# Reordering of the attention prologue of each batch (value products, first scores, rope products and their banks) and later slots for the next batch's input norm

A Trainium2 kernel in raw Bass, reviewed for correctness before it was run.

## The reference

~~~python
import numpy as np
import jax
import jax.numpy as jnp
def _softmax(x, axis=-1):
    return jax.nn.softmax(x, axis=axis)
def _gelu(x):
    return jax.nn.gelu(x, approximate=True)
def _silu(x):
    return jax.nn.silu(x)
def _sigmoid(x):
    return jax.nn.sigmoid(x)
def _layernorm(x, axis=-1, eps=1e-05):
    m = jnp.mean(x, axis=axis, keepdims=True)
    v = jnp.var(x, axis=axis, keepdims=True)
    return (x - m) / jnp.sqrt(v + eps)
def _scatter_add(tgt, idx, src, axis=0):
    return tgt.at[idx].add(src)
def _segment_sum(src, seg, n):
    return jax.ops.segment_sum(src, seg, n)
kernel_name = 'mk_seq_preln_d1_jaxref_r8_d9fec9'
def setup_inputs(seed: int=0):
    np.random.seed(seed)
    _w = jnp.asarray
    def _L0_attn_setup():
        import jax, jax.numpy as jnp
        import numpy as np
        import math
        B, L, F, N, EXP = (2, 128, 128, 16, 1)
        FI = int(F * EXP)
        ND = math.ceil(F / 16)
        EPS = 1e-05
        def _lin_init(k, o, i):
            s = 1.0 / np.sqrt(i)
            kw, kb = jax.random.split(k)
            W = jax.random.uniform(kw, (o, i), jnp.float32, -s, s)
            b = jax.random.uniform(kb, (o,), jnp.float32, -s, s)
            return (W, b)
        def _norm(x, axes):
            mu = x.mean(axes, keepdims=True)
            var = ((x - mu) ** 2).mean(axes, keepdims=True)
            return (x - mu) * jax.lax.rsqrt(var + EPS)
        key = jax.random.key(seed)
        ks = jax.random.split(key, 10)
        w_in, b_in = _lin_init(ks[0], FI, F)
        cs = 1.0 / np.sqrt(FI * 3)
        conv_w = jax.random.uniform(ks[1], (FI, FI, 3), jnp.float32, -cs, cs)
        conv_b = jax.random.uniform(ks[2], (FI,), jnp.float32, -cs, cs)
        A_log = jnp.log(jnp.tile(jnp.arange(1, N + 1, dtype=jnp.float32)[None, :], (FI, 1)))
        D = jnp.ones((FI,), jnp.float32)
        w_B, b_B = _lin_init(ks[3], N, FI)
        w_C, b_C = _lin_init(ks[4], N, FI)
        w_d1, b_d1 = _lin_init(ks[5], ND, FI)
        w_d2, b_d2 = _lin_init(ks[6], FI, ND)
        w_out, b_out = _lin_init(ks[7], F, FI)
        x = jax.random.normal(ks[8], (B, L, F), jnp.float32)
        return dict(x=x, w_in=w_in, b_in=b_in, conv_w=conv_w, conv_b=conv_b, A_log=A_log, D=D, w_B=w_B, b_B=b_B, w_C=w_C, b_C=b_C, w_d1=w_d1, b_d1=b_d1, w_d2=w_d2, b_d2=b_d2, w_out=w_out, b_out=b_out)
    _L0_attn_in = _L0_attn_setup()
    def _L0_ffn_setup():
        import jax, jax.numpy as jnp
        import numpy as np
        B, S, D = (2, 128, 128)
        H, HD = (16, 64)
        E_R = 31
        K_ACT = 3
        INTER = 128
        EPS = 1e-05
        BASE = 10000.0
        def _rmsnorm(x, gamma):
            rms = jnp.sqrt(jnp.mean(x * x, axis=-1, keepdims=True) + EPS)
            return x / rms * gamma
        def _rope(x, theta):
            seq = x.shape[2]
            angles = jnp.arange(seq, dtype=theta.dtype)[:, None] * theta
            cos = jnp.cos(angles)[None, None]
            sin = jnp.sin(angles)[None, None]
            x1, x2 = (x[..., 0::2], x[..., 1::2])
            return jnp.concatenate([x1 * cos - x2 * sin, x1 * sin + x2 * cos], axis=-1)
        def _forward(x, theta, gamma1, gamma2, q_w, q_b, k_w, k_b, v_w, v_b, o_w, o_b, router_w, router_b, sh_w1, sh_b1, sh_w2, sh_b2, re_w1, re_b1, re_w2, re_b2):
            b, s, d = x.shape
            xn = _rmsnorm(x, gamma1)
            q = (xn @ q_w + q_b).reshape(b, s, H, HD).transpose(0, 2, 1, 3)
            k = (xn @ k_w + k_b).reshape(b, s, H, HD).transpose(0, 2, 1, 3)
            v = (xn @ v_w + v_b).reshape(b, s, H, HD).transpose(0, 2, 1, 3)
            q = _rope(q, theta)
            k = _rope(k, theta)
            scale = 1.0 / np.sqrt(HD)
            scores = jnp.einsum('bhqd,bhkd->bhqk', q, k) * scale
            causal = jnp.tril(jnp.ones((s, s), dtype=bool))
            scores = jnp.where(causal, scores, -jnp.inf)
            attn = jax.nn.softmax(scores, axis=-1)
            ctx = jnp.einsum('bhqk,bhkd->bhqd', attn, v)
            ctx = ctx.transpose(0, 2, 1, 3).reshape(b, s, H * HD)
            attn_out = ctx @ o_w + o_b + xn
            an = _rmsnorm(attn_out, gamma2)
            shared = jax.nn.gelu(an @ sh_w1 + sh_b1, approximate=False) @ sh_w2 + sh_b2
            logits = an @ router_w + router_b
            aff = jax.nn.softmax(logits, axis=-1)
            topv, topi = jax.lax.top_k(aff, K_ACT)
            gates = jnp.sum(jax.nn.one_hot(topi, E_R, dtype=aff.dtype) * topv[..., None], axis=-2)
            h = jax.nn.gelu(jnp.einsum('bsd,edh->besh', an, re_w1) + re_b1[None, :, None, :], approximate=False)
            routed = jnp.einsum('bse,besh,ehd->bsd', gates, h, re_w2) + jnp.einsum('bse,ed->bsd', gates, re_b2)
            return shared + routed + an + attn_out
        key = jax.random.key(seed)
        ks = jax.random.split(key, 24)
        s = 0.02
        theta = BASE ** (-jnp.arange(HD // 2, dtype=jnp.float32) * 2.0 / HD)
        inp = {'x': jax.random.normal(ks[0], (B, S, D), jnp.float32), 'positions': jnp.arange(S, dtype=jnp.int32), 'theta': theta, 'gamma1': jnp.ones((D,), jnp.float32), 'gamma2': jnp.ones((D,), jnp.float32), 'q_w': jax.random.normal(ks[1], (D, H * HD), jnp.float32) * s, 'q_b': jnp.zeros((H * HD,), jnp.float32), 'k_w': jax.random.normal(ks[2], (D, H * HD), jnp.float32) * s, 'k_b': jnp.zeros((H * HD,), jnp.float32), 'v_w': jax.random.normal(ks[3], (D, H * HD), jnp.float32) * s, 'v_b': jnp.zeros((H * HD,), jnp.float32), 'o_w': jax.random.normal(ks[4], (H * HD, D), jnp.float32) * s, 'o_b': jnp.zeros((D,), jnp.float32), 'router_w': jax.random.normal(ks[5], (D, E_R), jnp.float32) * s, 'router_b': jnp.zeros((E_R,), jnp.float32), 'sh_w1': jax.random.normal(ks[6], (D, INTER), jnp.float32) * s, 'sh_b1': jnp.zeros((INTER,), jnp.float32), 'sh_w2': jax.random.normal(ks[7], (INTER, D), jnp.float32) * s, 'sh_b2': jnp.zeros((D,), jnp.float32), 're_w1': jax.random.normal(ks[8], (E_R, D, INTER), jnp.float32) * s, 're_b1': jnp.zeros((E_R, INTER), jnp.float32), 're_w2': jax.random.normal(ks[9], (E_R, INTER, D), jnp.float32) * s, 're_b2': jnp.zeros((E_R, D), jnp.float32)}
        return inp
    _L0_ffn_in = _L0_ffn_setup()
    _d = {'L0_attn_x': _L0_attn_in['x'], 'L0_attn_w_in': _L0_attn_in['w_in'], 'L0_attn_b_in': _L0_attn_in['b_in'], 'L0_attn_conv_w': _L0_attn_in['conv_w'], 'L0_attn_conv_b': _L0_attn_in['conv_b'], 'L0_attn_A_log': _L0_attn_in['A_log'], 'L0_attn_D': _L0_attn_in['D'], 'L0_attn_w_B': _L0_attn_in['w_B'], 'L0_attn_b_B': _L0_attn_in['b_B'], 'L0_attn_w_C': _L0_attn_in['w_C'], 'L0_attn_b_C': _L0_attn_in['b_C'], 'L0_attn_w_d1': _L0_attn_in['w_d1'], 'L0_attn_b_d1': _L0_attn_in['b_d1'], 'L0_attn_w_d2': _L0_attn_in['w_d2'], 'L0_attn_b_d2': _L0_attn_in['b_d2'], 'L0_attn_w_out': _L0_attn_in['w_out'], 'L0_attn_b_out': _L0_attn_in['b_out'], 'L0_ffn_positions': _L0_ffn_in['positions'], 'L0_ffn_theta': _L0_ffn_in['theta'], 'L0_ffn_gamma1': _L0_ffn_in['gamma1'], 'L0_ffn_gamma2': _L0_ffn_in['gamma2'], 'L0_ffn_q_w': _L0_ffn_in['q_w'], 'L0_ffn_q_b': _L0_ffn_in['q_b'], 'L0_ffn_k_w': _L0_ffn_in['k_w'], 'L0_ffn_k_b': _L0_ffn_in['k_b'], 'L0_ffn_v_w': _L0_ffn_in['v_w'], 'L0_ffn_v_b': _L0_ffn_in['v_b'], 'L0_ffn_o_w': _L0_ffn_in['o_w'], 'L0_ffn_o_b': _L0_ffn_in['o_b'], 'L0_ffn_router_w': _L0_ffn_in['router_w'], 'L0_ffn_router_b': _L0_ffn_in['router_b'], 'L0_ffn_sh_w1': _L0_ffn_in['sh_w1'], 'L0_ffn_sh_b1': _L0_ffn_in['sh_b1'], 'L0_ffn_sh_w2': _L0_ffn_in['sh_w2'], 'L0_ffn_sh_b2': _L0_ffn_in['sh_b2'], 'L0_ffn_re_w1': _L0_ffn_in['re_w1'], 'L0_ffn_re_b1': _L0_ffn_in['re_b1'], 'L0_ffn_re_w2': _L0_ffn_in['re_w2'], 'L0_ffn_re_b2': _L0_ffn_in['re_b2']}
    _x0 = _d['L0_attn_x']
    _d['L0_attn_x'] = jax.random.normal(jax.random.fold_in(jax.random.key(seed), 1), (4, 1024, 128), dtype=_x0.dtype)
    del _x0
    return _d
def reference(L0_attn_x, L0_attn_w_in, L0_attn_b_in, L0_attn_conv_w, L0_attn_conv_b, L0_attn_A_log, L0_attn_D, L0_attn_w_B, L0_attn_b_B, L0_attn_w_C, L0_attn_b_C, L0_attn_w_d1, L0_attn_b_d1, L0_attn_w_d2, L0_attn_b_d2, L0_attn_w_out, L0_attn_b_out, L0_ffn_positions, L0_ffn_theta, L0_ffn_gamma1, L0_ffn_gamma2, L0_ffn_q_w, L0_ffn_q_b, L0_ffn_k_w, L0_ffn_k_b, L0_ffn_v_w, L0_ffn_v_b, L0_ffn_o_w, L0_ffn_o_b, L0_ffn_router_w, L0_ffn_router_b, L0_ffn_sh_w1, L0_ffn_sh_b1, L0_ffn_sh_w2, L0_ffn_sh_b2, L0_ffn_re_w1, L0_ffn_re_b1, L0_ffn_re_w2, L0_ffn_re_b2):
    def _L0_attn_ref(x, w_in, b_in, conv_w, conv_b, A_log, D, w_B, b_B, w_C, b_C, w_d1, b_d1, w_d2, b_d2, w_out, b_out):
        import jax, jax.numpy as jnp
        import numpy as np
        import math
        B, L, F, N, EXP = (2, 128, 128, 16, 1)
        FI = int(F * EXP)
        ND = math.ceil(F / 16)
        EPS = 1e-05
        def _lin_init(k, o, i):
            s = 1.0 / np.sqrt(i)
            kw, kb = jax.random.split(k)
            W = jax.random.uniform(kw, (o, i), jnp.float32, -s, s)
            b = jax.random.uniform(kb, (o,), jnp.float32, -s, s)
            return (W, b)
        def _norm(x, axes):
            mu = x.mean(axes, keepdims=True)
            var = ((x - mu) ** 2).mean(axes, keepdims=True)
            return (x - mu) * jax.lax.rsqrt(var + EPS)
        x0 = x
        h = _norm(x, (1, 2)) @ w_in.T + b_in
        h0 = h
        hc = jnp.transpose(h, (0, 2, 1))
        hc = jax.lax.conv_general_dilated(hc, conv_w, (1,), [(1, 1)], dimension_numbers=('NCH', 'OIH', 'NCH'))
        hc = hc + conv_b[None, :, None]
        hc = jax.nn.silu(_norm(hc, (2,)))
        h = jnp.transpose(hc, (0, 2, 1))
        A = jnp.exp(A_log)
        Bm = h @ w_B.T + b_B
        Cm = h @ w_C.T + b_C
        Delta = jax.nn.softplus((h @ w_d1.T + b_d1) @ w_d2.T + b_d2)
        A_bar = jnp.exp(-Delta[..., None] * A)
        BX = (Delta * h)[..., None] * Bm[:, :, None, :]
        def comb(c1, c2):
            a1, b1 = c1
            a2, b2 = c2
            return (a1 * a2, a2 * b1 + b2)
        _, states = jax.lax.associative_scan(comb, (A_bar, BX), axis=1)
        y = jnp.einsum('blfn,bln->blf', states, Cm) + D * h
        g = y * jax.nn.silu(h0)
        out = _norm(g, (2,)) @ w_out.T + b_out + x0
        return out
    def _L0_ffn_ref(x, positions, theta, gamma1, gamma2, q_w, q_b, k_w, k_b, v_w, v_b, o_w, o_b, router_w, router_b, sh_w1, sh_b1, sh_w2, sh_b2, re_w1, re_b1, re_w2, re_b2):
        import jax, jax.numpy as jnp
        import numpy as np
        B, S, D = (2, 128, 128)
        H, HD = (16, 64)
        E_R = 31
        K_ACT = 3
        INTER = 128
        EPS = 1e-05
        BASE = 10000.0
        def _rmsnorm(x, gamma):
            rms = jnp.sqrt(jnp.mean(x * x, axis=-1, keepdims=True) + EPS)
            return x / rms * gamma
        def _rope(x, theta):
            seq = x.shape[2]
            angles = jnp.arange(seq, dtype=theta.dtype)[:, None] * theta
            cos = jnp.cos(angles)[None, None]
            sin = jnp.sin(angles)[None, None]
            x1, x2 = (x[..., 0::2], x[..., 1::2])
            return jnp.concatenate([x1 * cos - x2 * sin, x1 * sin + x2 * cos], axis=-1)
        def _forward(x, theta, gamma1, gamma2, q_w, q_b, k_w, k_b, v_w, v_b, o_w, o_b, router_w, router_b, sh_w1, sh_b1, sh_w2, sh_b2, re_w1, re_b1, re_w2, re_b2):
            b, s, d = x.shape
            xn = _rmsnorm(x, gamma1)
            q = (xn @ q_w + q_b).reshape(b, s, H, HD).transpose(0, 2, 1, 3)
            k = (xn @ k_w + k_b).reshape(b, s, H, HD).transpose(0, 2, 1, 3)
            v = (xn @ v_w + v_b).reshape(b, s, H, HD).transpose(0, 2, 1, 3)
            q = _rope(q, theta)
            k = _rope(k, theta)
            scale = 1.0 / np.sqrt(HD)
            scores = jnp.einsum('bhqd,bhkd->bhqk', q, k) * scale
            causal = jnp.tril(jnp.ones((s, s), dtype=bool))
            scores = jnp.where(causal, scores, -jnp.inf)
            attn = jax.nn.softmax(scores, axis=-1)
            ctx = jnp.einsum('bhqk,bhkd->bhqd', attn, v)
            ctx = ctx.transpose(0, 2, 1, 3).reshape(b, s, H * HD)
            attn_out = ctx @ o_w + o_b + xn
            an = _rmsnorm(attn_out, gamma2)
            shared = jax.nn.gelu(an @ sh_w1 + sh_b1, approximate=False) @ sh_w2 + sh_b2
            logits = an @ router_w + router_b
            aff = jax.nn.softmax(logits, axis=-1)
            topv, topi = jax.lax.top_k(aff, K_ACT)
            gates = jnp.sum(jax.nn.one_hot(topi, E_R, dtype=aff.dtype) * topv[..., None], axis=-2)
            h = jax.nn.gelu(jnp.einsum('bsd,edh->besh', an, re_w1) + re_b1[None, :, None, :], approximate=False)
            routed = jnp.einsum('bse,besh,ehd->bsd', gates, h, re_w2) + jnp.einsum('bse,ed->bsd', gates, re_b2)
            return shared + routed + an + attn_out
        del positions
        return _forward(x, theta, gamma1, gamma2, q_w, q_b, k_w, k_b, v_w, v_b, o_w, o_b, router_w, router_b, sh_w1, sh_b1, sh_w2, sh_b2, re_w1, re_b1, re_w2, re_b2)
    x = L0_attn_x
    x = x + _L0_attn_ref(_layernorm(x, axis=-1), L0_attn_w_in, L0_attn_b_in, L0_attn_conv_w, L0_attn_conv_b, L0_attn_A_log, L0_attn_D, L0_attn_w_B, L0_attn_b_B, L0_attn_w_C, L0_attn_b_C, L0_attn_w_d1, L0_attn_b_d1, L0_attn_w_d2, L0_attn_b_d2, L0_attn_w_out, L0_attn_b_out)
    x = x + _L0_ffn_ref(_layernorm(x, axis=-1), L0_ffn_positions, L0_ffn_theta, L0_ffn_gamma1, L0_ffn_gamma2, L0_ffn_q_w, L0_ffn_q_b, L0_ffn_k_w, L0_ffn_k_b, L0_ffn_v_w, L0_ffn_v_b, L0_ffn_o_w, L0_ffn_o_b, L0_ffn_router_w, L0_ffn_router_b, L0_ffn_sh_w1, L0_ffn_sh_b1, L0_ffn_sh_w2, L0_ffn_sh_b2, L0_ffn_re_w1, L0_ffn_re_b1, L0_ffn_re_w2, L0_ffn_re_b2)
    return x
_drawn_inputs = setup_inputs
def setup_inputs(seed=0):
    import zlib
    import numpy as np
    out = dict(_drawn_inputs(seed))
    spreads = {'L0_attn_D': (1.0, 0.2),
     'L0_ffn_gamma1': (1.0, 0.2),
     'L0_ffn_gamma2': (1.0, 0.2),
     'L0_ffn_q_b': (0.0, 0.8),
     'L0_ffn_k_b': (0.0, 0.8),
     'L0_ffn_v_b': (0.0, 0.273),
     'L0_ffn_o_b': (0.0, 0.1),
     'L0_ffn_router_b': (0.0, 0.8),
     'L0_ffn_sh_b1': (0.0, 0.8),
     'L0_ffn_sh_b2': (0.0, 0.316),
     'L0_ffn_re_b1': (0.0, 0.8),
     'L0_ffn_re_b2': (0.0, 0.8)}
    factors = {'L0_attn_conv_b': 8.0,
     'L0_attn_A_log': 3.046,
     'L0_attn_b_B': 4.878,
     'L0_attn_b_C': 7.009,
     'L0_attn_b_d1': 8.0,
     'L0_ffn_theta': 8.0,
     'L0_ffn_q_w': 8.0,
     'L0_ffn_k_w': 8.0,
     'L0_ffn_v_w': 8.0,
     'L0_ffn_router_w': 8.0,
     'L0_ffn_sh_w1': 8.0,
     'L0_ffn_sh_w2': 7.775,
     'L0_ffn_re_w1': 8.0,
     'L0_ffn_re_w2': 8.0}
    for name, (base, spread) in spreads.items():
        noise = np.random.default_rng([zlib.crc32(name.encode()), seed]).standard_normal(out[name].shape)
        drawn = base * np.exp(spread * noise) if base else spread * noise
        out[name] = jnp.asarray(drawn.astype(out[name].dtype))
    for name, factor in factors.items():
        out[name] = (out[name] * factor).astype(out[name].dtype)
    return out
~~~

## The kernel before

This version passed the check below.

Parts that the change does not touch are left out, as marked.

~~~python
from contextlib import ExitStack
import numpy as np
import concourse.bass as bass
from concourse import mybir
ALU = mybir.AluOpType
ACT = mybir.ActivationFunctionType
AX_X = mybir.AxisListType.X
F32 = mybir.dt.float32
F32R = mybir.dt.float32r
BF16 = mybir.dt.bfloat16
P = 128
BATCH, SEQ, DM = 4, 1024, 128
TILES = SEQ // P
HALF = 512
HALVES = SEQ // HALF
TPH = HALF // P
STATES = 16
DT_RANK = 8
HEADS, HD = 16, 64
PAIRS = HEADS // 2
EXPERTS = 32
ROUTED = 31
TOP = 3
SLOTS = 4
SPLITS = PAIRS
UNITS = EXPERTS * HALVES
HG_BUFS = 4
DOWN_LAG = 3
EPS = 1e-5
SCALE = HD ** -0.5
MASKED = -1e30
HIGHEST = 3e38
ENGINES = 5
C_B_IN, C_CONV_B, C_B_D1, C_B_D2, C_D, C_THETA, C_SIGN = range(7)
C_ALOG = 7
C_B1 = C_ALOG + STATES
C_QK = C_B1 + EXPERTS
NCOLS = C_QK + 4 * PAIRS
TWO_PI_A = 6.28125
TWO_PI_B = float(np.float32(np.round((2 * np.pi - TWO_PI_A) * 2.0 ** 17) / 2.0 ** 17))
TWO_PI_C = float(np.float32(2 * np.pi - TWO_PI_A - TWO_PI_B))
ROUNDER = float(1.5 * 2 ** 23)
PI_BELOW = 3.1415925
QUARTER = P // 4
UNITS_A = 2 * TILES
GROUPS = 2 * TILES + TILES
def unit(t):
    return t // 2, t % 2
def width(t):
    return P * (t // 2 + 1)
def cuts(t):
    w = width(t)
    return [(k, min(k + HALF, w)) for k in range(0, w, HALF)]
def group_at(t):
    return t if t < TILES else TILES + 2 * (t - TILES)
PT_STEP = (TPH - 1, TILES - 1)
PT_BLOCKS = tuple(PT_STEP[c] * (TPH - 1) + TPH * (c + 1) for c in range(HALVES))
PV_ALL = TPH + TILES
PV_FIRST = (0, TPH)
def pv_place(c, j):
    first = max(j - TPH * c, 0)
    at = PT_STEP[c] * first + j
    return slice(at, PT_STEP[c] * (TPH - 1) + j + 1, PT_STEP[c]), P * first
X_PAIR = 10
X_ALL = X_PAIR * PAIRS + 4
X0_AT, IN_AT, KEEP_X0_AT = (0, 2), (4, 6), (1, 3)
PROLOGUE_X = 6
PROJ_AT = (0, 2, 4, 6)
PROLOGUE_BANK = (7, 4, 5, 6)
SW_BANK = (2, 3)
V_AT = (9, 10)
SPREAD_AT, OUTPUT_AT = (12, 8), (14, 11)
PV_NEW_AT, PV_OLD_AT = (11, 12), (1, 3, 5, 7)
TILE_AT = {14: (4, 5), 15: (6,)}
NORM_AT = {(4, 1): ("stats", 0, 3), (4, 3): ("stats", 3, 6), (4, 5): ("stats", 6, 8), (4, 11): ("moments",),
           (5, 1): ("rows", 0, 3), (5, 3): ("rows", 3, 6), (5, 5): ("rows", 6, 8), (5, 11): ("sums", 0),
           (5, 12): ("sums", 1), (5, 13): ("partial",), (6, 3): ("global",), (6, 12): ("shift",)}
ROOT_STEP, SUM_STEP, SUM_SLOT = 4, 6, 1
HIGH_AT = {4: (0, 0, 0), 5: (0, 0, 1), 6: (0, 1, 0), 7: (0, 1, 1), 9: (1, 0, 0), 10: (1, 0, 1), 11: (1, 1, 0), 13: (1, 1, 1)}
FIRST_HIGH_AT = {0: (1, 0, 0), 1: (1, 0, 1), 2: (1, 1, 0), 3: (1, 1, 1)}
LOW_AT = {7: (0, 0), 8: (0, 1), 12: (1, 0), 14: (1, 1)}
FIRST_LOW_AT = {3: (1, 0), 4: (1, 1)}
def cols_of(c):
    return slice(c * HALF, (c + 1) * HALF)
def tiles_of(c):
    return slice(TPH * c, TPH * (c + 1))
def parts(n, slots, t):
    each = n // len(slots)
    return tuple(range(each * slots.index(t), each * (slots.index(t) + 1)))
def x_at(p, kind, k, first, last):
    base = X_PAIR * p + PROLOGUE_X - 2
    if last == 2:
        return base + (k if kind == "old" else 2 + k)
    if kind == "proj":
        return base + k + (2 if first else 0)
    if kind == "old":
        return base + 4 + k + (0 if last else (0, 2)[k])
    if kind == "vals":
        return base + k + (6 if first else 5)
    if kind == "x0":
        return base + k
    if kind == "in":
        return base + 2 + k
    return base + (6 if last else 8) + k
def program(nc, ins, out):
    with ExitStack() as ctx:
        def sb(name, shape, dt=F32, where=None):
            return (where or ctx).enter_context(nc.sbuf_tensor(name, shape, dt))
        def sem(name):
            return ctx.enter_context(nc.semaphore(name))
        ident = sb("ident", [P, P])
        row_masks = sb("row_masks", [P, HALF], BF16)
        fold32 = sb("fold32", [96, 32])
        fold = sb("fold", [96, 32], BF16)
        mean_of = sb("mean_of", [P, P])
        diag_d = sb("diag_d", [P, P])
        neg_a = sb("neg_a", [P, STATES])
        exp_a = sb("exp_a", [P, STATES])
        sign = sb("sign", [P, 1])
# ... lines 120 to 132 left out
        b2_all = sb("b2_all", [96, P])
        rows = sb("rows", [P, 4, P])
        router_b = sb("router_b", [P, EXPERTS])
        v_b = sb("v_b", [P, HEADS * HD])
# ... lines 137 to 139 left out
        GAMMAS_BANK = 3
        b_out_r, gamma1_r, gamma2_r, o_b_r = (rows[:, i, :] for i in range(4))
        xin = sb("xin", [P, TILES, P])
        resid = sb("resid", [P, TILES, P])
        partial = sb("partial", [P, 2])
        glob = sb("glob", [P, 3])
        stats = sb("stats", [P, TILES, 6])
# ... lines 147 to 238 left out
        ps = ctx.enter_context(nc.psum_tensor("ps", [P, 8, HALF], F32))
        def banks(a, n=2):
            return ps[:, a:a + n, :].rearrange("p a n -> p (a n)")
        T_BANK = 4
        CTX_BANK, X_BANK = 6, 7
# ... lines 244 to 281 left out
        DOWN_FREE = HALVES * SLOTS
        CREDITS = [(y_stored, 16), (a_taken, 2), (v_taken, 2), (scanned, 2), (bx_ready, 1),
# ... lines 284 to 299 left out
        PARTS, V_SMALL, V_ANGLES, V_FIRST, V_STEPS, V_OUTS, A_OUTS, A_STEPS = 1, 6, 20, 26, 111, 6, 16, 8
        GATE_BANK = 6
        CONV_OUT = (17, 19)
        def an_out(b, c):
            return (16, 18)[c] if b + 1 < BATCH else 16 + c
        def gates_out(b):
            return 20 if b + 1 < BATCH else 18
        def last_of(b):
            return 1 if b + 1 < BATCH else 2
        def tail_x(b, k):
            return X_ALL - 2 + k - (0 if b + 1 < BATCH else 4)
        DMA_ALL = 16 * (P // QUARTER)
        def part_end(eng, k):
# ... lines 313 to 316 left out
        R_GATED, R_BOTH, R_NEXT, R_NEXT_ALL, R_CONV = 0, 2, 4, 5, 8
        def r_out(b, c):
            return (6 if b + 1 < BATCH else 4) + c
        RSTDS = 9
        def root_at(b, k):
# ... lines 322 to 327 left out
        EARLY_IN = 16 * len(early)
        loads = [(resets[:, :], ins["c_resets"].broadcast_to((P, TILES * EXPERTS))),
# ... lines 330 to 332 left out
                 (v_b[:, :], ins["v_b"].broadcast_to((P, HEADS * HD)))]
        loads = [(rows[:, i, :], ins["rows"][i:i + 1, :].broadcast_to((P, P))) for i in range(4)] + loads
        ALL_IN = 16 * len(loads)
        P_STEPS = 5
        @block.sync
        def _(sp):
# ... lines 339 to 348 left out
            for b in range(BATCH):
# ... lines 350 to 358 left out
                def swap(p):
                    for c in range(HALVES) if p else (1,):
                        m = HALVES * (b * PAIRS + p) + c
                        for j in range(2):
# ... lines 363 to 404 left out
        def _(pool):
# ... lines 406 to 431 left out
            for b in range(BATCH):
# ... lines 433 to 502 left out
                def step(p, par, first):
                    n = b * PAIRS + p
                    if not first:
                        widen(n - 1, 1, x_at(p, "proj", 0, False, False) - 2)
                    for c in range(HALVES):
                        prepare(p + 1, 1 - par, c, lambda k: x_at(p, "proj", k, first, False),
                                lambda: widen(n, 0, None if first else x_at(p, "old", 0, False, False)) if c else None)
                        if (p, c) == (SUM_STEP, 0) and b + 1 < BATCH:
                            input_root(R_NEXT_ALL, slice(0, 1))
                pool.wait_ge(xn_split, 2 * b + 2)
# ... lines 513 to 523 left out
                for r in range(0, PAIRS // 2 - 1):
                    for k in range(2):
                        p = 2 * r + 1 + k
                        step(p, 1 - k, False)
                        if p + 2 < PAIRS:
                            split_pair(p + 2, r + 1 + k, 1 - k, x_at(p, "proj", 0, False, False))
                        if p == ROOT_STEP and b + 1 < BATCH:
                            input_root(R_NEXT, slice(0, TILES))
                n = b * PAIRS + PAIRS - 1
                widen(n - 1, 1, x_at(PAIRS - 1, "proj", 0, False, True) - 2)
                widen(n, 0, x_at(PAIRS - 1, "old", 0, False, last_of(b)))
                widen(n, 1, x_at(PAIRS - 1, "own", 0, False, last_of(b)))
# ... lines 536 to 566 left out
        def _(act):
# ... lines 568 to 594 left out
            for b in range(BATCH):
# ... lines 596 to 669 left out
                def step(p, par, first, last):
                    n = b * PAIRS + p
                    for t in range(UNITS_A):
                        exponentials(n, t)
                        if t == SPREAD_AT[1] and not first:
                            keep_factors(n - 1, 1, x_at(p, "old", 0, first, last))
                        if t == SPREAD_AT[0]:
                            keep_factors(n, 0, x_at(p, "own", 0, first, last))
                        if last == 1 and t in KEEP_X0_AT:
                            c = KEEP_X0_AT.index(t)
                            act.wait_ge(v_norm, 2 * b + 3)
                            keep_bank(x_at(p, "x0", c, first, last), xnT_m[:, cols_of(c)], x_shift[:, :], x_scale[:, :])
                        if last == 1 and t in IN_AT:
                            c = IN_AT.index(t)
                            keep_bank(x_at(p, "in", c, first, last), hpad[:, 1 + c * HALF:1 + (c + 1) * HALF], col(C_B_IN), 1.0)
                        if t > 0:
                            keep_turned(n, t - 1)
                        elif not first:
                            keep_turned(n - 1, UNITS_A - 1)
                        if t in FIRST_HIGH_AT and first:
                            high(n, par, *FIRST_HIGH_AT[t])
                        if t in HIGH_AT and not last:
                            high(n + 1, 1 - par, *HIGH_AT[t])
                for j in range(2):
# ... lines 694 to 755 left out
        def _(dve):
# ... lines 757 to 797 left out
            def signal_last(s):
                return lambda i, made: made.then_inc(s, 1) if i == TILES - 1 else None
            def input_norm(piece, i, at, made_before, bank):
                kind, n = piece[0], piece[1:]
# ... lines 802 to 806 left out
                elif kind == "moments":
# ... lines 808 to 812 left out
                    dve.tensor_scalar(ms[:, :], mv[:, :, 1], EPS, None, ALU.add).then_inc(ms_ready, 1)
                elif kind == "rows":
                    dve.wait_ge(rstd_ready, at)
                    normed(x0, lambda t: xin[:, t, :], signal_last(tok_ready), range(*n))
                elif kind == "sums":
                    c, = n
                    dve.wait_ge(tok_ready, made_before + 1)
                    st.did(dve.bn_stats(stats[:, c, :], both(x0[:, tiles_of(c), :])))
                elif kind == "partial":
                    st.wait()
                    dve.sem_inc(passed, 1)
                    st.link(dve.bn_aggr(mv[:, 0, :], stats[:, 0:2, :].rearrange("p a b -> p (a b)")))
                    st.link(dve.tensor_copy(partial[:, 0:1], mv[:, 0, 0:1]))
                    dve.scalar_tensor_tensor(partial[:, 1:2], mv[:, 0, 0:1], mv[:, 0, 0:1], mv[:, 0, 1:2], ALU.mult,
                                             ALU.add).then_inc(partial_ready, 1)
                elif kind == "global":
                    dve.wait_ge(global_sum, i + 1)
                    st.link(dve.tensor_copy(glob[:, 0:2], ps[:, bank, 0:2]))
                    st.link(dve.tensor_scalar(glob[:, 2:3], glob[:, 0:1], glob[:, 0:1], -1.0, ALU.mult, ALU.mult))
                    dve.tensor_scalar(ms[:, 0:1], glob[:, 1:2], glob[:, 2:3], EPS, ALU.add, ALU.add).then_inc(ms_ready, 1)
                else:
                    dve.wait_ge(rstd_ready, at + 1)
                    st.did(dve.tensor_copy(x_scale[:, :], rstd[:, 0:1]))
# ... lines 836 to 848 left out
            st = Steps(dve, v_step)
            for piece in NORM_AT.values():
                input_norm(piece, 0, 1, 0, 2)
            small_tables()
# ... lines 853 to 860 left out
            for b in range(BATCH):
# ... lines 862 to 905 left out
                for c in range(2):
                    dve.wait_ge(rstd_ready, root_at(b, R_GATED + c))
                    normed(g_tok, g_ps, lambda i, made: made.then_inc(v_taken, 1) if i % TPH == TPH - 1 else None,
                           range(TPH * c, TPH * (c + 1)))
                dve.wait_ge(p_step, P_STEPS * b + 2)
# ... lines 911 to 934 left out
                def sine(n, s, x, g, bank):
                    dve.wait_ge(x_out, X_ALL * b + x + 1)
                    dve.wait_ge(roped_ready, 4 * n + g + 1)
                    turned_of(s, g, bank, 1).then_inc(sine_ready, 1)
                def cosine(s, g, bank):
                    turned_of(s, g, bank, 0).then_inc(x_taken, 1)
                def values(s, par, x, c, bank):
                    dve.wait_ge(x_out, X_ALL * b + x + 1)
                    dve.tensor_tensor(
# ... lines 944 to 947 left out
                def low(n, par, c, h):
                    own, other, sl = slice(HD * h, HD * h + HD), slice(HD - HD * h, P - HD * h), cols_of(c)
                    dve.wait_ge(high_a, 4 * (HALVES * n + c) + 2 + h + 1 + 8)
                    dve.scalar_tensor_tensor(q_split[par][h][other, sl], roped[own, 1, sl], -SCALE,
                                             q_split[par][h][own, sl].bitcast(F32), ALU.mult, ALU.subtract
                                             ).then_inc(low_d, 1)
                def smallest(n, t):
                    bank = 2 * (t % 2)
                    dve.wait_ge(s_out, UNITS_A * n + t + 1)
                    if t < TILES:
                        scores = ps[:, bank, 0:width(t)]
                        dve.sem_inc(passed, 1)
                        dve.tensor_tensor_reduce(scores, scores, row_masks[:, HALF - width(t):HALF], 1.0, HIGHEST,
                                                 ALU.add, ALU.min, least[:, t:t + 1]).then_inc(least_ready, 1)
                    else:
                        scores = banks(bank)[:, 0:width(t)]
                        own = scores[:, width(t) - P:width(t)]
# ... lines 965 to 997 left out
                def step(p, par, first, last):
# ... lines 999 to 1001 left out
                    for t in range(UNITS_A):
                        if t in PROJ_AT and not last:
                            g = PROJ_AT.index(t)
                            sine(n + 1, p + 1, at("proj", g), g, X_BANK)
                        if t - 1 in PROJ_AT and not last:
                            g = PROJ_AT.index(t - 1)
                            cosine(p + 1, g, X_BANK)
                        if t == SPREAD_AT[1] + 1 and not first:
                            scale(n - 1, 1, at("old", 0))
                        if t == OUTPUT_AT[1] and not first:
                            add_output(1, at("old", 1))
                        if t in V_AT and not last:
                            values(p + 1, 1 - par, at("vals", V_AT.index(t)), V_AT.index(t), X_BANK)
                        if t == SPREAD_AT[0] + 1:
                            scale(n, 0, at("own", 0))
                        if t == OUTPUT_AT[0]:
                            add_output(0, at("own", 1))
                        if t in FIRST_LOW_AT and first:
                            low(n, par, *FIRST_LOW_AT[t])
                        if t in LOW_AT and not last:
                            low(n + 1, 1 - par, *LOW_AT[t])
                        if t == 1 and not first:
                            invert(n - 1, 1)
                        if t == TILES + 1:
                            invert(n, 0)
                        if t == OUTPUT_AT[0] and last:
                            out_moments(0, at("own", 1) + 1)
                        if t + 2 < UNITS_A:
                            smallest(n, t + 2)
                        elif not last:
                            smallest(n + 1, t + 2 - UNITS_A)
                        if (p, t) in NORM_AT and b + 1 < BATCH:
                            input_norm(NORM_AT[p, t], b + 1, root_at(b, R_NEXT), 2 * b + 2, 1)
                if b == 0:
                    dve.wait_ge(a_setup, 3)
                    dve.wait_ge(weights_in, ALL_IN)
                for j in range(2):
                    m = HALVES * b * PAIRS
                    dve.wait_ge(x_out, X_ALL * b + j + 1)
                    dve.wait_ge(roped_ready, 2 * m + j + 1)
                    cosine(0, j, PROLOGUE_BANK[j])
                    dve.wait_ge(sw_out, 2 * b + j + 1)
                    dve.scalar_tensor_tensor(roped[:, j, cols_of(0)], ps[:, SW_BANK[j], :], cols[:, C_QK + 2 * (1 - j) + 1:
                                             C_QK + 2 * (1 - j) + 2], sin_t[:, cols_of(0)], ALU.add, ALU.mult
                                             ).then_inc(sine_ready, 1)
                    dve.wait_ge(x_taken, X_ALL * b + j + 1)
                    dve.wait_ge(sine_ready, 2 * m + j + 1)
                    dve.sem_inc(passed, 1)
                    dve.tensor_tensor(roped[:, j, cols_of(0)], turned[:, 0, j, :], roped[:, j, cols_of(0)], ALU.subtract
                                      ).then_inc(roped_ready, 1)
                sine(b * PAIRS, 0, 2, 2, PROLOGUE_BANK[2])
                for h in range(2):
                    low(b * PAIRS, 0, 0, h)
                sine(b * PAIRS, 0, 3, 3, PROLOGUE_BANK[3])
                smallest(b * PAIRS, 0)
                cosine(0, 2, PROLOGUE_BANK[2])
                cosine(0, 3, PROLOGUE_BANK[3])
                smallest(b * PAIRS, 1)
                for c in range(2):
                    values(0, 0, 4 + c, c, PROLOGUE_BANK[c])
                step(0, 0, True, False)
                for r in range(0, PAIRS // 2 - 1):
                    for k in range(2):
                        step(2 * r + 1 + k, 1 - k, False, False)
                step(PAIRS - 1, 1, False, last_of(b))
                invert(b * PAIRS + PAIRS - 1, 1)
                out_normed(0)
                scale(b * PAIRS + PAIRS - 1, 1, tail_x(b, 0))
                add_output(1, tail_x(b, 1))
                out_moments(1, tail_x(b, 2))
                low_of_an(0)
                out_normed(1)
                if b + 1 < BATCH:
                    conv_moments(0, b * A_OUTS + CONV_OUT[0])
                wide = (P, TILES, ROUTED)
                dve.wait_ge(router_out, HALVES * (b + 1))
                st.link(dve.tensor_tensor(logits[:, :, :], ps[:, 6, 0:TILES * EXPERTS].rearrange("p (i e) -> p i e", i=TILES),
                                          router_b[:, :].unsqueeze(1).broadcast_to((P, TILES, EXPERTS)), ALU.add))
                st.did(dve.memset(aff[:, :, ROUTED:EXPERTS], 0.0))
                st.link(dve.tensor_reduce(red[:, 0, :], logits[:, :, 0:ROUTED], AX_X, ALU.max))
                dve.tensor_tensor(logits[:, :, 0:ROUTED], logits[:, :, 0:ROUTED],
                                  red[:, 0, :].unsqueeze(2).broadcast_to(wide), ALU.subtract).then_inc(aff_asked, 1)
                low_of_an(1)
                dve.wait_ge(aff_ready, b + 1)
                st.link(dve.tensor_reduce(red[:, 1, :], aff[:, :, 0:ROUTED], AX_X, ALU.add))
                st.link(dve.reciprocal(red[:, 0, :], red[:, 1, :]))
                st.link(dve.tensor_tensor(aff[:, :, 0:ROUTED], aff[:, :, 0:ROUTED],
                                          red[:, 0, :].unsqueeze(2).broadcast_to(wide), ALU.mult))
                full = (P, TILES, EXPERTS)
                dve.sem_inc(passed, 1)
                for i in range(TILES):
                    st.did(dve.max(big8[:, i, :], aff[:, i, 0:ROUTED]))
                st.wait()
                if b + 1 < BATCH:
                    conv_moments(1, b * A_OUTS + CONV_OUT[1])
                third = big8[:, :, TOP - 1:TOP].broadcast_to(full)
                st.did(dve.tensor_tensor(above[:, :, :], aff[:, :, :], third, ALU.is_gt))
                st.link(dve.tensor_tensor(equal[:, :, :], aff[:, :, :], third, ALU.is_equal))
                st.did(dve.tensor_reduce(red[:, 1, :], above[:, :, :], AX_X, ALU.add))
                st.link(dve.tensor_tensor_scan(both(struck[:, :, :]), resets[:, :], both(equal[:, :, :]), 0.0,
                                               ALU.mult, ALU.add))
# ... lines 1103 to 1142 left out
        def _(pe):
            pe.wait_ge(early_in, EARLY_IN)
            pe.wait_ge(p_setup, 4)
            def global_sums(i, bank):
                pe.wait_ge(partial_ready, i + 1)
                pe.matmul(ps[:, bank, 0:2], mean_of[:, :], partial[:, :], start=True, stop=True).then_inc(global_sum, 1)
            def turn(src, bank, n=P):
                for i in range(TPH):
                    made = pe.transpose(ps[0:n, bank, i * P:(i + 1) * P], src(i), ident[:, :])
                return made
            def cut(t, c, shift=0):
                return t[:, c * HALF + shift:(c + 1) * HALF + shift]
            def parts_product(o, w_high, w_low, x_high, x_low, first, last):
                pe.matmul(o, w_high, x_high, start=first, stop=False, skip_group_check=True)
# ... lines 1157 to 1186 left out
            for b in range(BATCH):
# ... lines 1188 to 1260 left out
                for c in range(2):
                    if c == 0:
                        pe.wait_ge(xa_half, b + 1)
                    else:
                        pe.wait_ge(tok_ready, 2 * b + 2)
                    a_bank(14 + c)
                    turn(lambda i: xa[:, TPH * c + i, :], c).then_inc(a_out, 1)
                def bank_free(x):
                    pe.wait_ge(x_taken, X_ALL * b + x)
                def project(g, par, bank):
                    c, j = divmod(g, 2)
                    parts_product(ps[:, bank, :], w_pair_high[par][:, 1 - j, :], w_pair_low[par][:, 1 - j, :],
                                  cut(xn_high, c), cut(xn_low, c), True, True).then_inc(x_out, 1)
                def values(s, c, bank):
                    for i in range(TPH):
                        at = TPH * c + i
# ... lines 1277 to 1301 left out
                                                ident[:, :])
                        made.then_inc(t_out, 1)
                def weigh_values(n, par, c, js):
                    if 0 in js:
                        pe.wait_ge(t_taken, GROUPS * n + (TILES, GROUPS)[c] + 2)
                        pe.wait_ge(ctx_ready, 2 * n + c + 1)
                    for j in js:
                        place, at = pv_place(c, j)
                        for g in range(2):
                            made = pe.matmul(ps[HD * g:HD * (g + 1), CTX_BANK, at:HALF].rearrange("p (i q) -> p i q", q=P),
                                             vals[par][:, j, g, :], probsT[c][:, g, place, :], start=(j == 0),
                                             stop=(j == TPH * (c + 1) - 1), skip_group_check=True)
                        made.then_inc(pv_out, 1)
                def weigh_tile(n, par, i):
                    if i == TPH:
                        pe.wait_ge(ctx_ready, 2 * n + 1 + 1)
                    pe.wait_ge(t_taken, GROUPS * n + group_at(2 * i + 1) + 2 + 2)
                    at = P * (i - TPH)
                    for j in range(i + 1):
                        for g in range(2):
                            made = pe.matmul(ps[HD * g:HD * (g + 1), CTX_BANK, at:at + P], vals[par][:, j, g, :],
                                             probsT[1][:, g, PT_STEP[1] * (i - TPH) + j, :], start=(j == 0), stop=(j == i),
                                             skip_group_check=True)
                    made.then_inc(pv_out, TILES // TPH)
                def spread_inverses(n, c):
                    pe.wait_ge(inv_ready, 2 * n + c + 1)
                    for i in range(TPH):
                        made = pe.transpose(ps[:, X_BANK, i * P:(i + 1) * P], inverse_wide[:, i * P:(i + 1) * P],
                                            ident[:, :])
                    made.then_inc(x_out, 1)
                def output(n, p, c):
                    pe.wait_ge(ctx_ready, 2 * n + c + 1 + 1)
                    for i in range(TPH):
                        made = pe.matmul(ps[:, X_BANK, i * P:(i + 1) * P], ctxT[:, i * P:(i + 1) * P],
                                         o_w[:, bass.ds(p, 1), :].rearrange("p o n -> p (o n)"), start=True, stop=True)
                    made.then_inc(x_out, 1)
                def step(p, par, first, last):
                    n = b * PAIRS + p
                    def at(kind, k):
                        return x_at(p, kind, k, first, last)
                    for t in range(UNITS_A):
                        if t > 0:
                            turn_probs(n, t - 1)
                        elif not first:
                            turn_probs(n - 1, UNITS_A - 1)
                        if t in PROJ_AT and not last:
                            g = PROJ_AT.index(t)
                            if g == 0:
                                pe.wait_ge(w_pair_split, SPLITS * b + p + 2)
                            bank_free(at("proj", g))
                            project(g, 1 - par, X_BANK)
                        if last == 1 and t in X0_AT:
                            c = X0_AT.index(t)
                            if c == 0:
                                pe.wait_ge(tok_ready, 2 * b + 3)
                            bank_free(at("x0", c))
                            turn(lambda i: x0[:, TPH * c + i, :], X_BANK).then_inc(x_out, 1)
                        if last == 1 and t in IN_AT:
                            c = IN_AT.index(t)
                            bank_free(at("in", c))
                            pe.matmul(ps[:, X_BANK, :], w_in[:, :], cut(xnT_m, c), start=True, stop=True).then_inc(x_out, 1)
                        if t == SPREAD_AT[1] and not first:
                            bank_free(at("old", 0))
                            spread_inverses(n - 1, 1)
                        if t == OUTPUT_AT[1] and not first:
                            bank_free(at("old", 1))
                            output(n - 1, p - 1, 1)
                        if t in V_AT and not last:
                            bank_free(at("vals", V_AT.index(t)))
                            values(p + 1, V_AT.index(t), X_BANK)
                        if t == SPREAD_AT[0]:
                            bank_free(at("own", 0))
                            spread_inverses(n, 0)
                        if t == OUTPUT_AT[0]:
                            bank_free(at("own", 1))
                            output(n, p, 0)
                        if t in PV_OLD_AT and not first:
                            weigh_values(n - 1, 1 - par, 1, parts(TILES, PV_OLD_AT, t))
                        if t in PV_NEW_AT:
                            weigh_values(n, par, 0, parts(TPH, PV_NEW_AT, t))
                        if (p, t) == (SUM_STEP, SUM_SLOT) and b + 1 < BATCH:
                            global_sums(b + 1, 1)
                        if t + 2 < UNITS_A:
                            scores(n, par, t + 2)
                        elif not last:
                            scores(n + 1, 1 - par, t + 2 - UNITS_A)
                        if last and t in TILE_AT:
                            for i in TILE_AT[t]:
                                weigh_tile(n, par, i)
                pe.wait_ge(w_pair_split, SPLITS * b + 1)
                for g in range(4):
                    if g % 2 == 0:
                        pe.wait_ge(xn_split, 2 * b + g // 2 + 1)
                    project(g, 0, PROLOGUE_BANK[g])
                    if g < 2:
                        if (b, g) == (0, 0):
                            pe.wait_ge(w_sw_split, 2)
                        parts_product(ps[:, SW_BANK[g], :], w_sw_high[:, 1 - g, :], w_sw_low[:, 1 - g, :], cut(xn_high, 0),
                                      cut(xn_low, 0), True, True).then_inc(sw_out, 1)
                for t in range(2):
                    scores(b * PAIRS, 0, t)
                for c in range(2):
                    bank_free(c + 1)
                    values(0, c, PROLOGUE_BANK[c])
                step(0, 0, True, False)
                for r in range(0, PAIRS // 2 - 1):
                    for k in range(2):
                        step(2 * r + 1 + k, 1 - k, False, False)
                step(PAIRS - 1, 1, False, last_of(b))
                n = b * PAIRS + PAIRS - 1
                turn_probs(n, UNITS_A - 1)
                bank_free(tail_x(b, 0))
                spread_inverses(n, 1)
                weigh_tile(n, 1, TILES - 1)
                bank_free(tail_x(b, 1))
                output(n, PAIRS - 1, 1)
                def turn_an(c):
                    pe.wait_ge(an_ready, HALVES * b + c + 1)
                    a_bank(an_out(b, c))
                    turn(lambda i: an[:, TPH * c + i, :], an_out(b, c) % 2).then_inc(a_out, 1)
                def route(c):
                    pe.wait_ge(a_taken, b * A_OUTS + an_out(b, c) + 1 + 2)
                    for i in range(TPH * c, TPH * (c + 1)):
                        made = pe.matmul(ps[:, 6, i * EXPERTS:(i + 1) * EXPERTS], anT[:, i * P:(i + 1) * P], w_router[:, :],
                                         start=True, stop=True)
                    made.then_inc(router_out, 1)
                turn_an(0)
                route(0)
                if b + 1 < BATCH:
                    convolve(b * A_OUTS + CONV_OUT[0], 0, 1)
                turn_an(1)
                route(1)
                if b + 1 < BATCH:
                    convolve(b * A_OUTS + CONV_OUT[1], 1, 1)
                def hidden(e, slot, c):
                    k = HALVES * (b * EXPERTS + e) + c
                    if c == 0:
                        pe.wait_ge(w12_split, b * EXPERTS + e + 1)
                    pe.wait_ge(hid_ready, k + 1)
                    parts_product(ps[:, c, :], w12_high[slot][:, 0, :], w12_low[slot][:, 0, :], cut(an_high, c),
                                  cut(an_low, c), True, True).then_inc(hid_out, 1)
                def gate_row(e, c):
                    k = HALVES * (b * EXPERTS + e) + c
                    pe.wait_ge(hg_ready, k + 1)
                    pe.matmul(ps[:, 2 + c, :], fold[:, bass.ds(e, 1)].broadcast_to((96, P)), cut(g3, c), start=True,
# ... lines 1447 to 1479 left out
                for i in range(HALVES * SLOTS):
                    ahead = i + DOWN_LAG
                    if ahead < HALVES * SLOTS:
                        up(EXPERTS - SLOTS + ahead // HALVES, ahead // HALVES, ahead % HALVES)
                    elif ahead > HALVES * SLOTS and b + 1 < BATCH:
                        skip_product(ahead - HALVES * SLOTS - 1, A_STEPS * (b + 1) + 2)
                    down(EXPERTS - SLOTS + i // HALVES, i // HALVES, i % HALVES)
# ... lines 1487 to 1502 left out
def kernel(**inputs):
# ... lines 1504 to 1512 left out
    cols[:, C_THETA] = np.tile(f["theta"], P // f["theta"].shape[0])
# ... lines 1514 to 1520 left out
    for j, name in enumerate("qk"):
        for i in range(2):
            w = f[name + "_w"][:, pick[i]].reshape(DM, PAIRS, P)
            w_pairs[:, :, 2 * j + i, :] = w.transpose(1, 0, 2)
            cols[:, C_QK + 2 * j + i::4] = f[name + "_b"][pick[i]].reshape(PAIRS, P).T
    rows = np.stack([m["b_out"], f["gamma1"], f["gamma2"], f["o_b"]])
    w12 = np.zeros((EXPERTS, P, 2, P), f32)
    w12[:ROUTED, :, 0], w12[ROUTED, :, 0] = f["re_w1"], f["sh_w1"]
# ... lines 1529 to 1533 left out
    arrays = dict(
        x=np.concatenate([m["x"], m["x"][:1]]), w_in=m["w_in"].T, conv_w=m["conv_w"].transpose(1, 2, 0),
        w_bc=np.concatenate([m["w_B"].T, m["w_C"].T], 1),
        b_bc=np.concatenate([m["b_B"], m["b_C"]])[None], w_d1=m["w_d1"].T, w_d2=m["w_d2"].T, w_out=m["w_out"].T, cols=cols, rows=rows,
        w_pairs=np.concatenate([w_pairs, w_pairs[:1]]), v_w=f["v_w"], v_b=f["v_b"][None], o_w=f["o_w"].reshape(PAIRS, P, DM).transpose(1, 0, 2),
        w12=w12, b2=np.concatenate([f["re_b2"], f["sh_b2"][None]] * 3), router_w=router_w, router_b=router_b,
# ... lines 1540 to 1542 left out
    ins = {k[3:]: nc.dram_tensor(k, v.shape, mybir.dt.from_np(v.dtype), kind="ExternalInput").ap()
           for k, v in arrays.items()}
    out = nc.dram_tensor("out_0", (BATCH, SEQ, DM), F32, kind="ExternalOutput").ap()
# ... lines 1546 to 1549 left out
~~~

## The change

The change shortens the start of each batch's attention phase. The value products of pair 0 move ahead of the first two score tiles, into banks 7 and 1. VectorE consumes the values before the cosine products of the second half, and TensorE starts projecting pair 1 once bank 7 is free instead of waiting for the whole prologue. The next batch's input norm pieces shift to later slots, with `partial` at (6, 0) and the global sum at slot 2 of step 6, to spread the VectorE load.

~~~diff
--- before.py
+++ after.py
@@ -67,16 +67,17 @@
 PROLOGUE_X = 6
 PROJ_AT = (0, 2, 4, 6)
 PROLOGUE_BANK = (7, 4, 5, 6)
 SW_BANK = (2, 3)
+VALUES_BANK = (7, 1)
 V_AT = (9, 10)
 SPREAD_AT, OUTPUT_AT = (12, 8), (14, 11)
 PV_NEW_AT, PV_OLD_AT = (11, 12), (1, 3, 5, 7)
 TILE_AT = {14: (4, 5), 15: (6,)}
 NORM_AT = {(4, 1): ("stats", 0, 3), (4, 3): ("stats", 3, 6), (4, 5): ("stats", 6, 8), (4, 11): ("moments",),
-           (5, 1): ("rows", 0, 3), (5, 3): ("rows", 3, 6), (5, 5): ("rows", 6, 8), (5, 11): ("sums", 0),
-           (5, 12): ("sums", 1), (5, 13): ("partial",), (6, 3): ("global",), (6, 12): ("shift",)}
-ROOT_STEP, SUM_STEP, SUM_SLOT = 4, 6, 1
+           (5, 3): ("rows", 0, 3), (5, 5): ("rows", 3, 6), (5, 11): ("rows", 6, 8), (5, 12): ("sums", 0),
+           (5, 13): ("sums", 1), (6, 0): ("partial",), (6, 3): ("global",), (6, 12): ("shift",)}
+ROOT_STEP, SUM_STEP, SUM_SLOT = 4, 6, 2
 HIGH_AT = {4: (0, 0, 0), 5: (0, 0, 1), 6: (0, 1, 0), 7: (0, 1, 1), 9: (1, 0, 0), 10: (1, 0, 1), 11: (1, 1, 0), 13: (1, 1, 1)}
 FIRST_HIGH_AT = {0: (1, 0, 0), 1: (1, 0, 1), 2: (1, 1, 0), 3: (1, 1, 1)}
 LOW_AT = {7: (0, 0), 8: (0, 1), 12: (1, 0), 14: (1, 1)}
 FIRST_LOW_AT = {3: (1, 0), 4: (1, 1)}
@@ -1052,14 +1053,14 @@
                 sine(b * PAIRS, 0, 2, 2, PROLOGUE_BANK[2])
                 for h in range(2):
                     low(b * PAIRS, 0, 0, h)
                 sine(b * PAIRS, 0, 3, 3, PROLOGUE_BANK[3])
-                smallest(b * PAIRS, 0)
-                cosine(0, 2, PROLOGUE_BANK[2])
-                cosine(0, 3, PROLOGUE_BANK[3])
-                smallest(b * PAIRS, 1)
-                for c in range(2):
-                    values(0, 0, 4 + c, c, PROLOGUE_BANK[c])
+                for t in range(2):
+                    smallest(b * PAIRS, t)
+                for c in range(2):
+                    values(0, 0, 4 + c, c, VALUES_BANK[c])
+                for g in range(2, 4):
+                    cosine(0, g, PROLOGUE_BANK[g])
                 step(0, 0, True, False)
                 for r in range(0, PAIRS // 2 - 1):
                     for k in range(2):
                         step(2 * r + 1 + k, 1 - k, False, False)
@@ -1339,17 +1340,22 @@
                     n = b * PAIRS + p
                     def at(kind, k):
                         return x_at(p, kind, k, first, last)
                     for t in range(UNITS_A):
+                        if first and t == 2:
+                            bank_free(6)
                         if t > 0:
                             turn_probs(n, t - 1)
                         elif not first:
                             turn_probs(n - 1, UNITS_A - 1)
                         if t in PROJ_AT and not last:
                             g = PROJ_AT.index(t)
                             if g == 0:
                                 pe.wait_ge(w_pair_split, SPLITS * b + p + 2)
-                            bank_free(at("proj", g))
+                            if first and g == 0:
+                                bank_free(3)
+                            else:
+                                bank_free(at("proj", g))
                             project(g, 1 - par, X_BANK)
                         if last == 1 and t in X0_AT:
                             c = X0_AT.index(t)
                             if c == 0:
@@ -1397,13 +1403,13 @@
                         if (b, g) == (0, 0):
                             pe.wait_ge(w_sw_split, 2)
                         parts_product(ps[:, SW_BANK[g], :], w_sw_high[:, 1 - g, :], w_sw_low[:, 1 - g, :], cut(xn_high, 0),
                                       cut(xn_low, 0), True, True).then_inc(sw_out, 1)
+                for c in range(2):
+                    bank_free(c + 1)
+                    values(0, c, VALUES_BANK[c])
                 for t in range(2):
                     scores(b * PAIRS, 0, t)
-                for c in range(2):
-                    bank_free(c + 1)
-                    values(0, c, PROLOGUE_BANK[c])
                 step(0, 0, True, False)
                 for r in range(0, PAIRS // 2 - 1):
                     for k in range(2):
                         step(2 * r + 1 + k, 1 - k, False, False)
~~~

## The check

The check is the build for the chip, then a run in the instruction-level simulator with its race detector on. The run must end, and the outputs must be finite and agree with the reference within bounds. The ways it can end:

A. it passes
B. a data race: two accesses to the same memory (SBUF, PSUM or DRAM) that nothing orders, a PSUM bank conflict among them
C. a semaphore race: a wait that different increments can meet, or an increment or clear that is not ordered with a wait and can change what the wait sees
D. deadlock or hang: instructions wait on each other for ever, whether the build finds the cycle, the simulator stops, or the run times out
E. NaN or inf turns up in an output or on the way
F. wrong values: finite, but they differ from the reference by more than the check allows
G. a read of memory that was never written or still holds another tile's data, or an access out of bounds
H. the build refuses the kernel: no space, an operand or instruction that the hardware rules do not allow, or a check of the builder such as low-precision accumulation
I. the chip stops the program with an error

## The review, before the run

**Increment order on `x_taken`.** `bank_free(x)` waits for `X_ALL * b + x`, so the order of VectorE's increments matters.
- Before: cosine 0, cosine 1, cosine 2, cosine 3, values 0, values 1. Consumption order equalled production order on `x_out`.
- After: cosine 0, cosine 1, values 0, values 1, cosine 2, cosine 3. Count 3 now means values 0, and cosines 2 and 3 are counts 5 and 6.

**TensorE, checked against the new order.**
- Bank 7: values 0 is written after `bank_free(1)` (cosine 0). `project` of pair 1 then waits `bank_free(3)` (values 0). Safe.
- Bank 4: first `turn_probs` at t = 1. Cosine 1 was covered by `bank_free(2)`. Safe, given groups alternate from `T_BANK = 4`.
- Banks 5 and 6: `if first and t == 2: bank_free(6)` precedes the turn into bank 5 and the context products at t = 11. Safe.
- Bank 1: values 1 is read before count 4. The next writer is `scores` of unit 8, issued at t = 6, after `bank_free(6)`. Its earlier user is the turn of `xa` with `a_bank(15)`. The projections of g = 2 wait `xn_split` for both halves, which should follow that read.
- `x_out`: four projections, then two values, give 5 and 6. VectorE's `values(0, 0, 4 + c, ...)` waits for exactly these.
- Value weights: PE reaches them earlier, without the waits inside `scores`. At b = 0 VectorE waits `a_setup` and `weights_in` before cosine 0, so `bank_free(1)` carries some ordering. The product's own waits are not shown.

**Pool, the other reader of `x_taken`.** `cosine` signals only through `.then_inc(x_taken, 1)`. VectorE combines only the first half of pair 0 itself, after `dve.wait_ge(x_taken, X_ALL * b + j + 1)`. The second half must be combined by Pool's `prepare`, which takes a function from k to an x position, as in `lambda k: x_at(p, "proj", k, first, False)`. The Pool prologue is left out of the listing and the change does not touch it.

The natural positions there are k = 2 and 3, hence waits for 3 and 4. These were exact before. Now values 0 and values 1 meet them, while cosines 2 and 3 are still to come on VectorE. `sine_ready` does not help, because sines 2 and 3 run before both. Pool could then read `turned[:, 0, j, :]` while or before cosine 2 or 3 writes it. No other visible wait orders that pair. Only a looser wait (5 and 6) in the hidden lines would save it. This is the place that deserves the least trust.

A stale read would also give wrong rotated keys and queries for rows 512 to 1023 of pair 0, but the race detector should speak first.

**Norm schedule.** The pieces keep their order and number, so step counts hold.
- `("rows", 6, 8)` at (5, 11) raises `tok_ready` before `sums` at (5, 12).
- `partial` at VectorE (6, 0) precedes PE's `global_sums` at (6, 2) and `global` at (6, 3). VectorE's t = 0 needs only PE work of t = 0, so there is no cycle.
- Bank 1 for the sums: the next writer is `scores` of unit 8 at t = 6. It follows the exponentials of unit 6, which need `smallest` of unit 6, issued after `global`. Safe.

**Deadlock in the prologue.** Values need cosines 0 and 1. Scores need the first half's splits. `smallest` needs scores. Cosines 2 and 3 follow without new waits. `sine` of pair 1 needs `roped_ready` from g = 2, whose cosine is earlier on VectorE. No cycle found.

**Numerics and shapes.** The operands are unchanged, and each value product still fills one bank.

A 0.27, B 0.58, C 0.03, D 0.04, E 0.01, F 0.04, G 0.02, H 0.01, I 0.00

Forecast: B.

## The result

The version failed with a data race.

~~~text
RaceCondition: Single-core race (core 0)
READ(turned) without proper synchronization with prior op WRITE(turned) which is DVE instruction #177, but this READ is only synchronized with DVE instructions through #175.
Prior Instruction I-12084 : DVE TensorScalarPtr out=[dt.float32@turned_set:[[2048, 128], [1, 512]]] in=[dt.float32@ps_set+2560:[[4096, 128], [1, 512]], dt.float32@cols_set+57:[[87, 128], [1, 1]], dt.float32@cos_t_set+512:[[1024, 128], [1, 512]]] op0=AluOpType.add reverse0=False op1=AluOpType.mult reverse1=False apply_transpose=False is_tensor_scalar_addr=False is_scalar_tensor_tensor=True is_tensor_tensor_scan=False negate_second_output=False  update:S[x_taken]++1
Current Instruction I-2163 :  PL TensorTensor out=[dt.float32@roped_set+512:[[2048, 128], [1, 512]]] in=[dt.float32@turned_set:[[2048, 128], [1, 512]], dt.float32@roped_set+512:[[2048, 128], [1, 512]]] op=AluOpType.add  update:S[roped_ready]++1
~~~

## The repair

A later version passed the same check. Against the failing version:

~~~diff
--- before.py
+++ after.py
@@ -506,19 +506,19 @@
                     if not first:
                         widen(n - 1, 1, x_at(p, "proj", 0, False, False) - 2)
                     for c in range(HALVES):
                         prepare(p + 1, 1 - par, c, lambda k: x_at(p, "proj", k, first, False),
                                 lambda: widen(n, 0, None if first else x_at(p, "old", 0, False, False)) if c else None)
                         if (p, c) == (SUM_STEP, 0) and b + 1 < BATCH:
                             input_root(R_NEXT_ALL, slice(0, 1))
                 pool.wait_ge(xn_split, 2 * b + 2)
                 for c in range(HALVES):
-                    prepare(0, 0, c, lambda k: k, lambda: None)
+                    prepare(0, 0, c, lambda k: k + 2, lambda: None)
                 pool.wait_ge(y_stored, 16 * b + 16)
                 pool.wait_ge(tok_ready, 2 * b + 2)
                 steps.link(pool.tensor_tensor(acc[:, :, :], xa[:, :, :], gamma1_r.unsqueeze(1).broadcast_to((P, TILES, P)),
                                               ALU.mult))
                 pool.tensor_tensor(acc[:, :, :], acc[:, :, :], o_b_r.unsqueeze(1).broadcast_to((P, TILES, P)),
                                    ALU.add).then_inc(acc_ready, 1)
                 step(0, 0, True)
                 split_pair(2, 1, 0, 4)
                 pool.sem_inc(passed, 1)
~~~

## Why

The fault is a wait on the count of `x_taken` that the change left pointing at the wrong event. `x_taken` has no labels. A waiter names a value, and the value stands for a buffer only as long as the incrementing engine keeps its order.

Before the change, VectorE raised `x_taken` in the prologue of each batch in the order cosine 0, 1, 2, 3, values 0, values 1. These are counts 1 to 6 above `X_ALL * b`, the same order in which TensorE raises `x_out`. The change moves the loop over `values(0, 0, 4 + c, c, VALUES_BANK[c])` ahead of the loop over `cosine(0, g, PROLOGUE_BANK[g])`. Now values 0 and 1 make counts 3 and 4, and cosines 2 and 3 make counts 5 and 6.

The change corrects TensorE's waits for this, with `bank_free(3)` for bank 7 and `bank_free(6)` at t = 2. GpSimd's `prepare(0, 0, c, lambda k: k, lambda: None)` still maps group 2 to position 2, the third increment. The body of `prepare` is left out. The message and the repair both fit a wait for position plus one, as in VectorE's own `X_ALL * b + j + 1`.

The operands in the message fit this reading.
- The prior write reads `ps_set+2560`, and 2560 / 512 is bank 5, which is `PROLOGUE_BANK[2]`. It reads `cos_t_set+512`, the second half, and updates `x_taken`. It is the prologue's cosine 2, writing `turned[:, 0, 0, :]`.
- The current instruction is a Pool add that reads `turned` at offset 0 and writes `roped_set+512`. It combines the second half of pair 0 for j = 0.
- The write is VectorE instruction #177, and the read is ordered only through #175. One visible product, values 1, lies between values 0 and cosine 2. So #175 fits values 0, the maker of count 3. That step is inferred from the numbering.

VectorE raises `sine_ready` for groups 2 and 3 before either value product, so that semaphore cannot order the pair. Group 3 has the same fault, with values 1 as count 4 against cosine 3 as count 6. The message stops at the first pair and does not show it.

The repair changes one expression, `lambda k: k` to `lambda k: k + 2`. Group 2 then waits for count 5 and group 3 for count 6, each attached to the cosine that writes the bytes about to be read. In the prologue lines that are printed, only VectorE raises `x_taken`, and it does so in one order. No other maker of those counts is visible, so this reads as a cure and not a silencing. The increment inside `values` and parts of the other engines' prologues are left out.

The new banks in `VALUES_BANK`, the earlier value products on TensorE, the two new `bank_free` conditions and the moved norm pieces all stay in the repaired version. It passed, so none of them had to be undone. The new order on VectorE stays as well. What had to change was the wait that no longer matched it.

The evidence does not settle what `prepare` does for c = 0 of pair 0, whose combination VectorE makes itself. The pass shows only that the shift blocks nothing there. Nor does the message say which values an unchecked run would give.

## On a chip

Yes, this can do harm on a chip. The Trainium skill's page "Trainium Architecture — The Big Picture" says the engines run in parallel and synchronise only through semaphores, so GpSimd may read `turned` before or during cosine 2's write and put old products into rows 512 to 1023 of the rotated keys or queries. That rests on the page and the code; how often the read would come too early on a chip is not run.

## The review in hindsight

The forecast was right in letter, buffer and engine pair. The step that decided it was writing down the old and new order of increments and then looking for waiters on `x_taken` beyond TensorE. From the second half of pair 0 having no combination on VectorE, the review placed the reader in GpSimd's left-out prologue and gave its waits as 3 and 4. The tool's #175 fits the first of these. It also ruled out `sine_ready` as a substitute.

One wording is wrong: "Only a looser wait (5 and 6)". A wait for 5 and 6 is stricter than one for 3 and 4. The numbers themselves are the ones the repair reaches.

The lines cleared for TensorE, bank 1 and the norm schedule stayed unchanged in the version that passed.

## What to carry to other kernels

When instructions that raise a shared counting semaphore are reordered, list the new meaning of every count and then visit every waiter on every engine, including engines whose code the change does not touch. A wait that is still satisfied may now be satisfied by a different event. Where two counters ran in the same order before, such as one for produced and one for consumed, check each use that takes a single position for both. A semaphore raised by an earlier step of the same chain does not cover a later write.
